# A change to a kernel

A Trainium2 kernel in raw Bass. Each change is traced through the code before it is run; then its result is given, and at the end why.

## The inputs

The reference program's inputs, by name, type and shape:

~~~text
x: float32 [8, 128, 512]
ctx_4096: float32 [8, 128, 512]
fside_Bx32xSxS2_0: float32 [8, 32, 128, 128]
mask_BxSxS2_bk0: bool [8, 128, 128]
L0_attn_up_w: float32 [128, 512]
L0_attn_gate_w: float32 [128, 512]
L0_attn_local_point: float32 [128]
L0_attn_local_approx_output: float32 [512, 128]
L0_attn_fuse_weight: float32 [512, 128, 6]
L0_attn_discount_factor: float32 [6]
L0_attn_ffn_gate_w: float32 [1248, 512]
L0_attn_ffn_up_w: float32 [1248, 512]
L0_attn_ffn_down_w: float32 [512, 1248]
L0_xattn_Wq: float32 [512, 4096]
L0_xattn_Wk: float32 [512, 4096]
L0_xattn_Wv: float32 [512, 4096]
L0_xattn_Wo: float32 [4096, 512]
L0_ffn_W_org: float32 [512, 512]
L0_ffn_lora_down: float32 [8, 512, 64]
L0_ffn_lora_up: float32 [8, 64, 512]
L0_ffn_lora_keys: float32 [8, 128]
L0_ffn_Wq: float32 [128, 512]
L1_attn_qkv_w: float32 [12288, 512]
L1_attn_out_w: float32 [512, 4096]
L1_attn_gate_w: float32 [4096, 512]
L1_attn_norm_w: float32 [4096]
L1_xattn_Wq: float32 [512, 512]
L1_xattn_Wk: float32 [512, 128]
L1_xattn_Wv: float32 [512, 128]
L1_xattn_Wo: float32 [512, 512]
L1_ffn_weight_q3: int8 [8192, 12]
L1_ffn_weight_norm: float32 [8192, 1]
L1_ffn_bias: float32 [512]
~~~

## The kernel

This version passes the check below. Parts that the changes do not touch are left out, as marked.

~~~python
import numpy as np
import concourse.bass as bass
from concourse import mybir
from contextlib import ExitStack
FP32 = mybir.dt.float32
F32R = mybir.dt.float32r
I32 = mybir.dt.int32
U8 = mybir.dt.uint8
ACT = mybir.ActivationFunctionType
ALU = mybir.AluOpType
AX = mybir.AxisListType
P = 128
B, S, D = 8, 128, 512
T = B * S
KC = D // P
HALF = T // 2
HB = B // 2
NSLOT, PIECE = 5, 1024
TAYLOR = 7
FG = 5
FPAD = FG * 256
# ... lines 22 to 32 stand in the diff
CONSTS_IN = ["identity", "local_point", "discount", "bias", "lora_keys", "lora_wq", "expert_rows", "norm_w",
             "one", "block_mask", "q3", "q3_norm"]
FFN_STEPS = [("F", 0), ("O", 0), ("F", 1), ("O", 1), ("F", 2), ("O", 2), ("F", 3), ("O", 3)]
L0X_STEPS = [("T", 0), ("F", 0), ("V", 0), ("T", 1), ("F", 1), ("O", 0), ("V", 1), ("T", 2), ("F", 2), ("O", 1),
             ("V", 2), ("T", 3), ("F", 3), ("O", 2), ("V", 3), ("F", 4), ("S", 0), ("O", 3), ("F", 5), ("F", 6),
             ("F", 7)]
L1A_STEPS = [("F", 0), ("V", 0), ("F", 1), ("O", 0), ("V", 1), ("F", 2), ("O", 1), ("V", 2), ("F", 3), ("O", 2),
             ("V", 3), ("F", 4), ("O", 3), ("F", 5), ("S", 0), ("F", 6), ("F", 7), ("F", 8), ("F", 9)]
def halves(engine, groups, half):
    last = groups - 1
# ... lines 43 to 48 left out
def starts(order, per):
    at, out = 0, {}
# ... lines 51 to 54 left out
PJ = starts(PJ_ORDER, PJ_PER)
HI = starts(PJ_ORDER, {k: v if k in ("ln", "l0x", "l1xv", "l1x", "l1f") else 0 for k, v in PJ_PER.items()})
OU = starts(OU_ORDER, OU_PER)
SC = dict(l0x=0, l1a=HG * B, l1x=2 * HG * B)
PV = dict(l0x=0, l1a=HG * B, l1x=2 * HG * B)
TP = dict(l0x=0, l1x=HG * B)
W_T, W_F, W_X, W_L = 0, 1, 1 + FG, 1 + FG + HG
SLOT = dict(
    taylor=[0] * 5,
    ffn=[1, 1, 1],
    l0x=[1 + FG, 1 + FG, 1 + FG, 1],
    l0f=[1 + FG + HG, 1 + FG + HG, 1 + FG + HG, 1 + HG, 1],
    l0f_up=2 + FG + HG,
    l1a=[3 + FG + HG, 2 + FG + HG, 2 + FG + HG, 2 + HG, 2],
    l1x=[3 + FG + 2 * HG, 2 + FG + 2 * HG, 2 + FG + 2 * HG, 2 + 2 * HG, 2 + HG],
    l1x_o=[3 + FG + 2 * HG, 3 + 2 * HG],
)
def build(nc, a):
    ctx = ExitStack()
    with ctx:
        def sb(name, shape, dt=FP32):
            return ctx.enter_context(nc.sbuf_tensor(name, shape, dt))
        def psum(name):
            return ctx.enter_context(nc.psum_tensor(name, [P, 512], FP32))
        def sem(name):
            return ctx.enter_context(nc.semaphore(name))
        RAW = sb("raw", [P, NSLOT, PIECE])
        WH = sb("w_hi", [P, NSLOT, PIECE], F32R)
        WL = sb("w_lo", [P, NSLOT, PIECE], F32R)
        X = sb("x", [P, B, D])
        XTH = sb("xt_hi", [P, KC, T], F32R)
        XTL = sb("xt_lo", [P, KC, T], F32R)
        with ExitStack() as shared:
            Y = shared.enter_context(nc.sbuf_tensor("y", [P, B, D], FP32))
            SQ = shared.enter_context(nc.sbuf_tensor("sumsq", [P, B, 256], FP32))
            G = shared.enter_context(nc.sbuf_tensor("gate", [P, 2, 512], FP32))
            F = shared.enter_context(nc.sbuf_tensor("silu", [P, 2, 512], FP32))
        CH = sb("ctx_hi", [P, KC, T], F32R)
        CL = sb("ctx_lo", [P, KC, T], F32R)
        NA = 3840
        AH = sb("act_hi", [P, NA], F32R)
        AL = sb("act_lo", [P, NA], F32R)
        with ExitStack() as shared:
# ... lines 98 to 112 stand in the diff
        ST = sb("bn_stats", [P, B, 6])
        MV = sb("bn_mean_var", [P, B, 2])
        VE = sb("var_eps", [P, B])
        SD = sb("std", [P, B])
        RS = sb("rstd", [P, B])
        LP = sb("local_point", [P, 1])
        DC = sb("discount", [P, 6])
        CE = sb("coef_exp", [P, 6])
        MX = sb("row_max", [P, 4, 4])
        NM = sb("neg_max", [P, 4, 4])
        SU = sb("row_sum", [P, 4, 2])
        SM = sb("row_sum_min", [P, 2])
        RC = sb("row_recip", [P, 8])
# ... lines 126 to 133 left out
        LSM = sb("lora_stats", [B, 4])
# ... lines 135 to 138 left out
        ONE = sb("one", [P, 1])
        BM = sb("block_mask", [P, GQ])
# ... lines 141 to 143 left out
        pj = [psum("pj0"), psum("pj1")]
        sc = [psum("sc0"), psum("sc1")]
        tp = psum("tp")
        pv = psum("pv")
        ou = [psum("ou0"), psum("ou1")]
        consts_in, x_in, fs_in, mask_in, out_done = sem("consts_in"), sem("x_in"), [sem("fs_in0"), sem("fs_in1")], sem("mask_in"), sem("out_done")
        dt_in = sem("dt_in")
        w_in = [sem(f"w_in{s}") for s in range(NSLOT)]
        w_scaled = sem("w_scaled")
        w_hi = [sem(f"w_hi{s}") for s in range(NSLOT)]
        w_ready = [sem(f"w_ready{s}") for s in range(NSLOT)]
        pool_gate, dve_gate = sem("pool_gate"), sem("dve_gate")
        c_in, c_hi, c_ready = [sem("c_in0"), sem("c_in1")], sem("c_hi"), sem("c_ready")
        passed = sem("passed")
        ln_stat, ln_aggr, ln_var, ln_std, ln_rstd, ln_x = (sem(n) for n in
            ("ln_stat", "ln_aggr", "ln_var", "ln_std", "ln_rstd", "ln_x"))
        pj_full, pj_hi, pj_done = sem("pj_full"), sem("pj_hi"), sem("pj_done")
        ou_full, x_done = sem("ou_full"), sem("x_done")
        sc_full, sc_done = sem("sc_full"), sem("sc_done")
        tp_full, pt_hi, tp_done = sem("tp_full"), sem("pt_hi"), sem("tp_done")
        pv_full, ct_hi, pv_done = sem("pv_full"), sem("ct_hi"), sem("pv_done")
        ce_ready, ta_u, ta_d, ta_k, ta_t, ta_hi, ta_lo = (sem(n) for n in
            ("ce_ready", "ta_u", "ta_d", "ta_k", "ta_t", "ta_hi", "ta_lo"))
        ff_sg, ff_g, ff_h, ff_hi, ff_lo = (sem(n) for n in ("ff_sg", "ff_g", "ff_h", "ff_hi", "ff_lo"))
        m_ready, fm_ready = sem("m_ready"), [sem("fm_ready0"), sem("fm_ready1")]
        sx_nm, sx_exp, sx_sm, sx_rc, sx_pn = (sem(n) for n in ("sx_nm", "sx_exp", "sx_sm", "sx_rc", "sx_pn"))
        lf_sum, lf_pe, lf_v, lf_a, lf_f, lf_hi, lf_lo = (sem(n) for n in
            ("lf_sum", "lf_pe", "lf_v", "lf_a", "lf_f", "lf_hi", "lf_lo"))
        y_zero, la_sg, la_f, la_hi, la_lo, la_sd, la_sdhi, la_sdlo, la_sq, la_sqa, la_gf, la_gfhi, la_gflo = (
# ... lines 173 to 180 stand in the diff
        def wslot(t, s, cols):
            return t[:, s, :].rearrange("p (c n) -> p c n", n=cols)
        def wpair(t, s, cols):
            return t[:, s:s + 2, :].rearrange("p s (c n) -> p (s c) n", n=cols)
        def qk(t, which, h):
            return t[:, (2 * which + h) * 512:(2 * which + h + 1) * 512]
        def vt(t, j):
            return t[:, 2048 + j * 256:2048 + (j + 1) * 256]
        def tile_a(t, n=0):
            return t[:, 3072 + n * 256:3328 + n * 256]
        def tile_b(t):
            return t[:, 3584:3840]
        def grp(t, m):
            return t[:, m * 512:(m + 1) * 512]
# ... lines 195 to 203 stand in the diff
        GT = [FSF[:, 0:256], FSF[:, 256:512]]
        SQT = [FSF[:, 512:768], FSF[:, 768:1024]]
        HF = [MF[:, 0:512], MF[:, 512:1024]]
        SG = PR[:, 0, :]
        def part(t, j):
            return t[:, j // 2, (j % 2) * 256:(j % 2 + 1) * 256]
        def score(j):
            return sc[j // 2][:, (j % 2) * 256:(j % 2 + 1) * 256]
        def turned_probs(j):
            return tp[:, (j % 2) * 256:(j % 2 + 1) * 256]
        def nth(base, i, per, j):
            return i * per + (base + j), (base + j) % 2
# ... lines 216 to 218 left out
        def _(sp):
            def load(s, k, src):
                if not isinstance(k, int) or k > 0:
                    sp.wait_ge(w_ready[s], k)
                sp.dma_start(RAW[:, s, :], src).then_inc(w_in[s], 16)
# ... lines 224 to 234 left out
            sp.dma_start(MI[:], a["mask"]).then_inc(mask_in, 16)
# ... lines 236 to 253 left out
            with sp.Fori(0, HG) as i:
                for s in range(4):
                    load(s, i + SLOT["l0x"][s], a["l0x_w"][bass.ds(i, 1), s].rearrange("a p n -> (a p) n"))
                for hf in range(2):
                    sp.wait_ge(sx_nm, i * B + (hf + 1) * HB)
                    sp.dma_start(FS[:, hf].rearrange("p b h s -> p (b h s)"),
                                 a["side"][bass.ds(i, 1), hf].rearrange("a p n -> (a p) n")).then_inc(fs_in[hf], 16)
# ... lines 261 to 288 left out
        def _(pool):
            def hold(*waits):
                for s, v in waits:
                    pool.wait_ge(s, v)
                pool.sem_inc(passed, 1)
            def split(s, k, free=None, scale=None):
# ... lines 295 to 300 left out
                pool.tensor_tensor(WL[:, s, :], RAW[:, s, :], f32(WH[:, s, :]), ALU.subtract).then_inc(w_ready[s], 1)
            def split_ctx(n):
                for c in range(KC):
                    src = FSF[:, (c % 2) * T:(c % 2 + 1) * T]
                    pool.wait_ge(c_in[c % 2], 16 * (2 * n + c // 2 + 1))
                    pool.tensor_tensor(CH[:, c, :], src, ONE[:].broadcast_to((P, T)), ALU.mult).then_inc(c_hi, 1)
                    pool.wait_ge(c_hi, KC * n + c + 1)
                    pool.tensor_tensor(CL[:, c, :], src, f32(CH[:, c, :]), ALU.subtract).then_inc(c_ready, 1)
            def scale_powers(s):
                for j in range(2):
                    m = 2 * (s - 1) + j
                    if 1 <= m < TAYLOR:
                        blk = RAW[:, s, j * 512:(j + 1) * 512]
                        pool.tensor_scalar(blk, blk, CE[:, m - 1:m], None, ALU.mult).then_inc(w_scaled, 1)
# ... lines 315 to 351 left out
            pool.wait_ge(ou_full, OU["l0f"] + 2 * B)
            with pool.Fori(0, HG) as i:
                for s, ahead in enumerate((8, 6, 0, 4)):
                    split(s, i + SLOT["l1a"][s], (pj_full, i * 20 + (PJ["l1a"] - ahead)))
                split(4, i + SLOT["l1a"][4], (ou_full, i * B + OU["l1a"]))
            if LAST < 5:
                return
            for s, ahead in enumerate((8, 6, 0, 4)):
                split(s, SLOT["l1x"][s], (pj_full, PJ["l1a"] + HG * 20 - ahead))
            split(4, SLOT["l1x"][4], (ou_full, OU["l1a"] + HG * B))
            pool.wait_ge(la_y, B)
# ... lines 363 to 380 stand in the diff
                (wh, wl), (xh, xl) = w, x
                pe.matmul(out, wh, xh, start=first, stop=False)
                pe.matmul(out, wh, xl, start=False, stop=False)
                return pe.matmul(out, wl, xh, start=False, stop=last)
            def pj_free(n):
                if not isinstance(n, int) or n >= 2:
                    pe.wait_ge(pj_done, n - 1)
# ... lines 388 to 390 left out
            def layer_norm(l):
                for b in range(B):
# ... lines 393 to 397 left out
                    last.then_inc(pj_full, 1)
                pe.wait_ge(pj_done, PJ[f"ln{l}"] + B)
            def project(fill, w, x, width=512):
                n, bank = fill
                pj_free(n)
                for c in range(KC):
                    last = mm3(pj[bank][:, 0:width], w(c), x(c), c == 0, c == KC - 1)
                last.then_inc(pj_full, 1)
            def both(ts, f):
                return tuple(f(t) for t in ts)
            XT, C, W, A = (XTH, XTL), (CH, CL), (WH, WL), (AH, AL)
# ... lines 409 to 559 left out
            def l1a_half(now, before):
                for kind, n in L1A_STEPS:
# ... lines 562 to 577 left out
                    elif kind == "S":
                        pe.wait_ge(la_lo, i * 16 + (hf * 8 + 6))
                        pe.wait_ge(sc_done, i * B + (SC["l1a"] + hf * HB + 2))
# ... lines 581 to 586 left out
                    elif kind == "V":
# ... lines 588 to 590 left out
                        pe.wait_ge(pv_done, t + (PV["l1a"] + 1))
# ... lines 592 to 595 left out
                        last.then_inc(pv_full, 1)
# ... lines 597 to 607 left out
            pe.wait_ge(la_sqa, HG * B + 2)
# ... lines 609 to 623 left out
            for hf in range(2):
                if hf:
                    pe.wait_ge(kr_lo, 1)
                for m, bank in enumerate((sc[0], sc[1], ou[0], ou[1])):
                    for c in range(KC):
                        w = both(W, lambda t: wpair(t, 2, 512)[:, c, m * P:(m + 1) * P])
                        last = mm3(bank[:], w, wide(C, hf)(c), c == 0, c == KC - 1)
                last.then_inc(kr_full, 1)
# ... lines 632 to 642 stand in the diff
                    if u == 0:
                        pe.wait_ge(kx_ready, i * 16 + (2 * (m // 2) + 2))
                    pe.wait_ge(lx_exp, i * 16 + (m + 1))
                    r = slice(64 * u, 64 * u + 64)
                    mm3(sc[bank][:], both(A, lambda t: q1(t, c)[r, bb * S:(bb + 1) * S]),
# ... lines 648 to 700 stand in the diff
            pe.wait_ge(w_deq, 1)
            for c in range(KC):
                n, bank = nth(PJ["l1f"], 0, 0, c)
                pj_free(n)
                for o in range(KC):
                    last = pe.transpose(pj[bank][:, o * P:(o + 1) * P], RAW[:, 0:2, :].rearrange("p s (o i) -> p (s o) i", i=512)[:, o, c * P:(c + 1) * P], IDN[:])
                last.then_inc(pj_full, 1)
            layer_norm(5)
            for b in range(B):
                n, bank = nth(OU["l1f"], 0, 0, b)
# ... lines 711 to 715 left out
        def _(act):
            def hi(fill, dst, src, scale=1.0):
                act.wait_ge(pj_full, fill[0] + 1)
                act.activation(dst, src, ACT.Copy, scale=scale).then_inc(pj_hi, 1)
# ... lines 720 to 725 left out
            act.sem_inc(lx_exp, 2)
            act.sem_inc(la_sq, 1)
            act.wait_ge(consts_in, 16 * len(CONSTS))
            act.activation(CE[:], DC[:], ACT.Exp, scale=-1.0).then_inc(ce_ready, 1)
            layer_norm(0)
            for hf in range(2):
                if hf:
                    act.wait_ge(ou_full, OU["taylor"] + HB)
                for m in range(TAYLOR):
                    act.wait_ge(ta_t, hf * TAYLOR + m + 1)
                    act.activation(grp(AH, m), TY[3 * (m % 2)], ACT.Copy).then_inc(ta_hi, 1)
            def ffn_half(now, before):
                for kind, f in FFN_STEPS:
                    if kind == "F" and now:
# ... lines 740 to 742 left out
                        if f % 2 == 0:
                            act.wait_ge(pj_full, n + 1)
                            act.wait_ge(pj_done, n)
                            act.activation(SG, pj[bank][:], ACT.Sigmoid).then_inc(ff_sg, 1)
                        else:
                            act.wait_ge(pj_done, n + 1)
                            if j == 0:
                                act.wait_ge(ou_full, i * B + (OU["ffn"] + hf * HB - HB))
                            act.activation(grp(AH, 2 * hf + j), HF[j], ACT.Copy).then_inc(ff_hi, 1)
# ... lines 752 to 755 left out
            def l0x_half(now, before):
                for kind, n in L0X_STEPS:
# ... lines 758 to 764 left out
                    def exps(j):
                        act.wait_ge(sx_nm, i * B + (hf * HB + j + 9))
                        for h in range(2):
                            p = part(PR, j)[:, h * S:(h + 1) * S]
                            last = act.activation(p, p, ACT.Exp, bias=NM[:, j, h:h + 1], accum_out=SU[:, j, h:h + 1])
                        last.then_inc(sx_exp, 1)
                    if kind == "F":
                        fill = nth(PJ["l0x"], i, 16, hf * 8 + n)
# ... lines 773 to 794 left out
            act.activation(LS[:], sc[1][0:B, 0:E], ACT.Exp, bias=LSM[:, 1:2], scale=P ** -0.5,
                           accum_out=LSM[:, 2:3]).then_inc(lf_a, 1)
            for hf in range(2):
                if hf:
                    act.wait_ge(ou_full, OU["l0f"] + B + HB)
                for e in range(KC):
                    n, bank = nth(PJ["l0f"], 0, 0, hf * 4 + e)
                    act.wait_ge(pj_done, n + 1)
                    act.activation(grp(AH, e), TY[bank], ACT.Copy).then_inc(lf_hi, 1)
# ... lines 804 to 807 left out
            def l1a_half(now, before):
                def tile_hi(i, hf, j):
                    t = i * B + (hf * HB + j)
                    act.wait_ge(sc_done, t + (SC["l1a"] + 3))
                    act.wait_ge(pv_full, t + (PV["l1a"] - 1))
                    act.activation(tile_a(AH, j % 2), part(PR, j), ACT.Copy).then_inc(la_sdhi, 1)
                def fill_hi(i, hf, f):
                    x = f if f < 4 else f - 2
                    act.wait_ge(pj_done, i * 20 + (PJ["l1a"] + hf * 10 + f + 1))
                    dst = qk(AH, f // 2, f % 2) if f < 4 else vt(AH, f - 6)
                    act.activation(dst, F[:, x % 2, 0:dst.shape[1]], ACT.Copy).then_inc(la_hi, 1)
                for kind, n in L1A_STEPS:
# ... lines 820 to 826 left out
                    if kind == "F":
                        m, bank = nth(PJ["l1a"], i, 20, hf * 10 + n)
                        act.wait_ge(pj_full, m + 1)
                        if n in (4, 5):
                            act.wait_ge(pv_done, i * B + (PV["l1a"] + hf * HB + 1))
                            act.activation(G[:, n - 4, :], pj[bank][:], ACT.Sigmoid).then_inc(la_sg, 1)
                        else:
# ... lines 834 to 836 left out
                            act.activation(F[:, x % 2, 0:w], pj[bank][:, 0:w], ACT.Sigmoid).then_inc(la_sg, 1)
# ... lines 838 to 844 left out
                    else:
                        bank = n % 2
                        act.wait_ge(pv_full, t + (PV["l1a"] + 1))
                        act.wait_ge(la_sqa, t + 1)
                        act.activation(SQT[bank], pv[:, 0:256], ACT.Square).then_inc(la_sq, 1)
                        act.wait_ge(pv_done, t + (PV["l1a"] + 2))
                        act.wait_ge(ou_full, t + OU["l1a"])
                        act.activation(tile_b(AH), GT[bank], ACT.Copy).then_inc(la_gfhi, 1)
                        if n < 2:
                            tile_hi(i, hf, n + 2)
            halves(act, HG, l1a_half)
            act.wait_ge(la_v, 1)
            act.activation(SSD[:], SS[:], ACT.Sqrt).then_inc(la_a, 1)
# ... lines 858 to 869 stand in the diff
                    last = act.activation(CH[:, m, hf * HALF:(hf + 1) * HALF], bank[:], ACT.Copy)
# ... lines 871 to 900 stand in the diff
                fill = nth(PJ["l1f"], 0, 0, c)
                hi(fill, wpair(WH, 0, 512)[:, c, :], pj[fill[1]][:])
            layer_norm(5)
        @block.vector
        def _(dve):
            def lo(fill, hi_at, dst, src, hi_part, scale=None):
                dve.wait_ge(pj_hi, hi_at + 1)
                if scale is None:
                    dve.tensor_tensor(dst, src, f32(hi_part), ALU.subtract).then_inc(pj_done, 1)
                else:
                    dve.scalar_tensor_tensor(dst, src, scale, f32(hi_part), ALU.mult, ALU.subtract).then_inc(pj_done, 1)
# ... lines 912 to 914 left out
            def layer_norm(l):
                if l == 4:
                    dve.wait_ge(la_y, B)
                elif l:
                    dve.wait_ge(x_done, OU[{1: "l0x", 2: "l0f", 3: "l1a", 5: "l1f"}[l]])
# ... lines 920 to 929 left out
                dve.reciprocal(RS[:], SD[:]).then_inc(ln_rstd, 1)
                dve.wait_ge(ln_rstd, l + 1)
                def turned(b):
                    n, bank = nth(PJ[f"ln{l}"], 0, 0, b)
                    at = (slice(None), slice(None), slice(b * S, (b + 1) * S))
                    lo((n, bank), HI[f"ln{l}"] + b, XTL[at], pj[bank][:].rearrange("p (c s) -> p c s", c=KC), XTH[at])
                for b in range(B):
                    if b >= 2:
                        dve.wait_ge(pj_full, PJ[f"ln{l}"] + b - 1)
                    dve.tensor_scalar(PR[:, b % 2, :], X[:, b, :], MV[:, b, 0:1], RS[:, b:b + 1],
                                      ALU.subtract, ALU.mult).then_inc(ln_x, 1)
# ... lines 941 to 943 left out
            def dequantise():
# ... lines 945 to 969 left out
                step(dve.tensor_scalar(wf, wf, 1.0 / 7.0, None, ALU.mult))
                step(dve.tensor_tensor(wg, wg, QN2[:].unsqueeze(2).broadcast_to((P, 64, 32)), ALU.mult))
                dve.tensor_tensor(wg, wg, norm.unsqueeze(2).broadcast_to((P, 64, 32)), ALU.subtract).then_inc(w_deq, 1)
            dve.sem_inc(sc_done, 2)
            dve.sem_inc(tp_done, 2)
            dve.sem_inc(pv_done, 1)
# ... lines 976 to 981 stand in the diff
                up, delta, keep = TY[0], TY[1], TY[2]
                n0, bank0 = nth(PJ["taylor"], 0, 0, 2 * hf)
                dve.wait_ge(pj_full, n0 + 1)
                if hf:
                    dve.wait_ge(ta_lo, TAYLOR)
                dve.tensor_copy(up, pj[bank0][:]).then_inc(ta_t, 1)
                dve.wait_ge(pj_full, n0 + 2)
                dve.wait_ge(ta_t, hf * TAYLOR + 1)
                dve.tensor_scalar(delta, pj[1 - bank0][:], LP[:], None, ALU.subtract).then_inc(ta_d, 1)
                dve.wait_ge(ta_d, hf + 1)
                dve.tensor_scalar(keep, delta, -2.5, None, ALU.is_ge).then_inc(pj_done, 1)
                dve.wait_ge(pj_done, n0 + 1)
                dve.scalar_tensor_tensor(keep, delta, 2.5, keep, ALU.is_le, ALU.mult).then_inc(pj_done, 1)
                for m in range(TAYLOR):
                    if m + 1 < TAYLOR:
                        src, dst = TY[3 * (m % 2)], TY[3 * ((m + 1) % 2)]
# ... lines 998 to 1000 left out
                        if m + 1 == 5:
                            dve.tensor_tensor(dst, src, delta, ALU.mult).then_inc(ta_k, 1)
                            dve.wait_ge(ta_k, hf + 1)
                            dve.tensor_tensor(dst, dst, keep, ALU.mult).then_inc(ta_t, 1)
                        else:
                            dve.tensor_tensor(dst, src, delta, ALU.mult).then_inc(ta_t, 1)
                    dve.wait_ge(ta_hi, hf * TAYLOR + m + 1)
                    dve.tensor_tensor(grp(AL, m), TY[3 * (m % 2)], f32(grp(AH, m)), ALU.subtract).then_inc(ta_lo, 1)
# ... lines 1009 to 1011 left out
            def ffn_half(now, before):
                def chunk_lo(i, hf, j):
                    dve.wait_ge(ff_hi, i * 4 + (2 * hf + j + 1))
                    g = 2 * hf + j
                    dve.tensor_tensor(grp(AL, g), HF[j], f32(grp(AH, g)), ALU.subtract).then_inc(ff_lo, 1)
                for kind, f in FFN_STEPS:
                    if kind == "F" and now:
# ... lines 1019 to 1021 left out
                        if f % 2 == 0:
                            dve.wait_ge(ff_sg, i * 4 + (2 * hf + j + 1))
                            dve.wait_ge(pj_done, n)
                            dve.tensor_tensor(HF[j], pj[bank][:], SG, ALU.mult).then_inc(pj_done, 1)
                            if j:
                                chunk_lo(i, hf, 0)
                        else:
                            dve.wait_ge(pj_full, n + 1)
                            dve.wait_ge(pj_done, n)
                            dve.tensor_tensor(HF[j], HF[j], pj[bank][:], ALU.mult).then_inc(pj_done, 1)
# ... lines 1032 to 1044 left out
            def l0x_half(now, before):
                def biased_max(i, hf, j):
# ... lines 1047 to 1050 left out
                    for h in range(2):
                        last = dve.tensor_tensor_reduce(
                            out=part(PR, j)[:, h * S:(h + 1) * S], in0=score(j)[:, h * S:(h + 1) * S],
                            in1=FS[:, hf, j, h, :], scale=1.0, scalar=-3e38, op0=ALU.add, op1=ALU.max,
                            accum_out=MX[:, j, h:h + 1])
# ... lines 1056 to 1068 left out
                for kind, n in L0X_STEPS:
# ... lines 1070 to 1076 left out
                    if kind == "F":
                        fill = nth(PJ["l0x"], i, 16, hf * 8 + n)
                        at = i * 16 + (HI["l0x"] + hf * 8 + n)
# ... lines 1080 to 1146 left out
            def l1a_half(now, before):
                def fill_lo(i, hf, f):
                    x = f if f < 4 else f - 2
                    at = (lambda t: qk(t, f // 2, f % 2)) if f < 4 else (lambda t: vt(t, f - 6))
                    dve.wait_ge(la_hi, i * 16 + (hf * 8 + x + 1))
                    dve.tensor_tensor(at(AL), F[:, x % 2, 0:at(AL).shape[1]], f32(at(AH)), ALU.subtract).then_inc(la_lo, 1)
                def decayed(i, hf, j):
# ... lines 1154 to 1156 left out
                    dve.wait_ge(sc_full, i * B + (SC["l1a"] + hf * HB + 2 * (j // 2) + 2))
                    dve.tensor_tensor(part(PR, j), score(j), DT[:], ALU.mult).then_inc(sc_done, 1)
                def tile_lo(i, hf, j):
                    t = i * B + (hf * HB + j)
                    dve.wait_ge(la_sdhi, t + 1)
                    dve.tensor_tensor(tile_a(AL, j % 2), part(PR, j), f32(tile_a(AH, j % 2)),
                                      ALU.subtract).then_inc(la_sdlo, 1)
                for kind, n in L1A_STEPS:
# ... lines 1165 to 1171 left out
                    if kind == "F":
                        m, bank = nth(PJ["l1a"], i, 20, hf * 10 + n)
                        dve.wait_ge(la_sg, m + (1 - PJ["l1a"]))
                        if n in (4, 5):
                            g = G[:, n - 4, :]
                            dve.tensor_scalar(g, g, NW[:, bass.ds(i * 2 + (n - 4), 1)], None, ALU.mult).then_inc(pj_done, 1)
                        else:
                            x = n if n < 4 else n - 2
                            w = 512 if n < 4 else 256
                            dve.tensor_tensor(F[:, x % 2, 0:w], F[:, x % 2, 0:w], pj[bank][:, 0:w],
                                              ALU.mult).then_inc(pj_done, 1)
# ... lines 1183 to 1192 left out
                    elif kind == "V":
                        bank, b = n % 2, hf * HB + n
                        dve.wait_ge(la_sq, t + 2)
                        dve.tensor_tensor(GT[bank].rearrange("p (h s) -> p h s", h=2),
                                          pv[:, 0:256].rearrange("p (h s) -> p h s", h=2),
                                          G[:, :, n * S:(n + 1) * S], ALU.mult).then_inc(pv_done, 1)
                        dve.tensor_tensor(SQ[:, b, :], SQ[:, b, :], SQT[bank], ALU.add).then_inc(la_sqa, 1)
                        dve.wait_ge(la_gfhi, t + 1)
                        dve.tensor_tensor(tile_b(AL), GT[bank], f32(tile_b(AH)), ALU.subtract).then_inc(la_gflo, 1)
                        if n < 2:
                            tile_lo(i, hf, n + 2)
                    else:
                        m, bank = nth(OU["l1a"], i, B, hf * HB + n)
                        add_output(m, bank, Y[:, hf * HB + n, :])
            halves(dve, HG, l1a_half)
            dve.wait_ge(la_ss, 1)
            dve.tensor_scalar(SS[:], tp[:, 0:B], 1.0 / (2 * HG * P), EPS, ALU.mult, ALU.add).then_inc(la_v, 1)
            dve.wait_ge(la_a, 1)
            dve.reciprocal(YR[:], SSD[:]).then_inc(la_v, 1)
            dve.wait_ge(la_v, 2)
            for b in range(B):
                dve.scalar_tensor_tensor(X[:, b, :], Y[:, b, :], YR[:, b:b + 1], X[:, b, :],
# ... lines 1215 to 1230 stand in the diff
                at = slice(hf * HALF, (hf + 1) * HALF)
                for m, bank in enumerate((sc[0], sc[1], ou[0], ou[1])):
                    last = dve.tensor_tensor(CL[:, m, at], bank[:], f32(CH[:, m, at]), ALU.subtract)
# ... lines 1234 to 1241 stand in the diff
                    dve.tensor_reduce(MX[:, bank, :], sc[bank][:].rearrange("p (h s) -> p h s", h=GQ),
# ... lines 1243 to 1278 stand in the diff
            for c in range(KC):
                fill = nth(PJ["l1f"], 0, 0, c)
                lo(fill, HI["l1f"] + c, wpair(WL, 0, 512)[:, c, :], pj[fill[1]][:], wpair(WH, 0, 512)[:, c, :])
            layer_norm(5)
            for b in range(B):
                dve.tensor_tensor(X[:, b, :], X[:, b, :], BIAS[:], ALU.add).then_inc(bias_added, 1)
            for b in range(B):
                n, bank = nth(OU["l1f"], 0, 0, b)
# ... lines 1287 to 1290 left out
def blocks(w):
    return w.reshape(-1, P, w.shape[-1]).transpose(1, 0, 2)
def kernel(**inputs):
# ... lines 1294 to 1303 left out
    for dst, src in zip(fp, (g[L0 + "ffn_gate_w"], g[L0 + "ffn_up_w"], g[L0 + "ffn_down_w"].T)):
# ... lines 1305 to 1309 left out
    def square(w):
        return blocks(w).reshape(P, 2, PIECE).transpose(1, 0, 2)
    ffn = np.stack([in_cols(fp[0]), in_cols(fp[1]), out_rows(fp[2])], 1)
    X0 = "L0_xattn_"
    l0x = np.stack([in_cols(g[X0 + n].T) for n in ("Wq", "Wk", "Wv")] + [out_rows(g[X0 + "Wo"])], 1)
    F0 = "L0_ffn_"
    l0f = np.concatenate([square(g[F0 + "W_org"].T),
                          square(g[F0 + "lora_down"].transpose(1, 0, 2).reshape(D, E * R)),
                          square(g[F0 + "lora_up"].reshape(E * R, D))])
    qkv = g[L1 + "qkv_w"].reshape(2 * HG, 3, P, D).transpose(1, 0, 2, 3).reshape(3, 2 * HG * P, D)
    l1a = np.stack([in_cols(qkv[n]) for n in range(3)] + [in_cols(g[L1 + "gate_w"]), out_rows(g[L1 + "out_w"].T)], 1)
    X1 = "L1_xattn_"
# ... lines 1322 to 1328 stand in the diff
    slope = (1.0 / 2.0 ** (8.0 / 32)) ** (np.arange(32) + 1.0) * (1.0 - 1 / (32 - 1 + 1e-05) + 1e-05)
    diff = np.arange(S)[None, :] - np.arange(S)[:, None]
    decay = np.where(diff >= 0, np.exp(-slope[:, None, None] * np.maximum(diff, 0)), 0.0).astype(np.float32)
    decay = decay.reshape(HG, 2, P, S).transpose(0, 2, 1, 3).reshape(HG, P, 256)
    experts = (np.arange(E * R)[None, :] // R == np.arange(E)[:, None]).astype(np.float32)
    arrays = dict(
        x=g["x"], ctx_t=g["ctx_4096"].reshape(T, KC, P).transpose(1, 2, 0), side=side,
        mask=g["mask_BxSxS2_bk0"].view(np.int32).transpose(1, 0, 2),
        taylor_w=tw, ffn_w=ffn, l0x_w=l0x, l0f_w=l0f, l1a_w=l1a, l1x_w=l1x,
        identity=np.eye(P, dtype=np.float32), local_point=g[L0 + "local_point"].reshape(P, 1),
        discount=np.broadcast_to(g[L0 + "discount_factor"], (P, 6)),
        bias=np.broadcast_to(g["L1_ffn_bias"], (P, D)), lora_keys=g[F0 + "lora_keys"].T,
# ... lines 1341 to 1354 left out
~~~

## The check

Each version is built for the chip and then run in the instruction-level simulator with its race detector on. The run must end, and the outputs must be finite and agree with the reference within bounds. A version can fail by a data race, a semaphore race, a deadlock, NaN or inf, wrong values, a read of memory that it has not written, or a refusal by the build. The simulator fills memory that was never written with NaN and refuses most reads of bytes that still belong to an earlier tile. The race detector takes semaphore waits and drains, with what follows from them, as order. Queue order serves between TensorE's matmuls and transposes, except in the row-tile case below; on another engine it does not order a compute instruction's write after an earlier compute instruction's read, whatever the distance. It also counts as data races, when nothing orders them, two engines on one PSUM bank and 32-partition quadrant, reads included; two matmuls from different row tiles of one tiling mode into one bank and quadrant; and two Pool instructions in which different Q7 cores both read or both write the same 16 partitions, the cores being counted from each operand's start partition. A wait on an engine's compute instruction covers its earlier compute instructions. Most reads of SBUF or PSUM bytes last written under another tensor's name are refused, padding included.

## Change 1, to the kernel above

~~~diff
--- before.py
+++ after.py
@@ -22,11 +22,10 @@
 HG = 16
 E, R = 8, 64
 KVH, GQ, HD = 8, 4, 16
-VW = HD + 2
 EPS = 1e-5
 MASKED = 1e30
 LAST = 9
-PJ_PER = dict(ln=B, taylor=4, ffn=FG * 8, l0x=HG * 16, l0f=8, l1a=HG * 20, l1xv=B, l1x=4 * 6, l1f=4)
+PJ_PER = dict(ln=B, taylor=4, ffn=FG * 8, l0x=HG * 16, l0f=8, l1a=HG * 20, l1xv=B, l1x=4 * KC, l1f=4)
 PJ_ORDER = ["ln0", "taylor", "ffn", "ln1", "l0x", "ln2", "l0f", "ln3", "l1a", "ln4", "l1xv", "l1x", "l1f", "ln5"]
 OU_PER = dict(taylor=B, ffn=FG * B, l0x=HG * B, l0f=2 * B, l1a=HG * B, l1x=B, l1f=B)
 OU_ORDER = ["taylor", "ffn", "l0x", "l0f", "l1a", "l1x", "l1f"]
@@ -98,15 +97,17 @@
             FS = shared.enter_context(nc.sbuf_tensor("side", [P, 2, HB, 2, S], FP32))
         KXH = sb("keys_hi", [P, 2, 512], F32R)
         KXL = sb("keys_lo", [P, 2, 512], F32R)
-        M = sb("mask_bias", [P, B, S])
+        with ExitStack() as shared:
+            M = shared.enter_context(nc.sbuf_tensor("mask_bias", [P, B, S], FP32))
+            MI = shared.enter_context(nc.sbuf_tensor("mask_int", [P, B, S // 4], I32))
+            QI = shared.enter_context(nc.sbuf_tensor("q3_int", [P, 4, 64, 3], I32))
+        VP = sb("values_padded", [P, 2, PIECE], F32R)
         PR = sb("probs", [P, 2, 512])
         DT = sb("decay", [P, 256])
         IDN = sb("identity", [P, P])
-        MI = sb("mask_int", [P, B, S // 4], I32)
         BIAS = sb("bias", [P, D])
         Q3 = sb("q3_packed", [P, 4, 16 * 3], I32)
         QN = sb("q3_norm", [P, 4, 16])
-        QI = sb("q3_int", [P, 4, 64, 3], I32)
         QT = sb("q3_tmp", [P, 4, 64], I32)
         QU = sb("q3_tmp2", [P, 4, 64], I32)
         QN2 = sb("q3_norm2", [P, 64])
@@ -173,8 +174,9 @@
             sem(n) for n in ("y_zero", "la_sg", "la_f", "la_hi", "la_lo", "la_sd", "la_sdhi", "la_sdlo", "la_sq",
                              "la_sqa", "la_gf", "la_gfhi", "la_gflo"))
         la_ss, la_v, la_a, la_y = sem("la_ss"), sem("la_v"), sem("la_a"), sem("la_y")
-        v_ones, kr_full, kr_hi, kr_lo, kx_ready, lx_max, lx_nm, lx_exp, lx_rc, lx_on = (sem(n) for n in
-            ("v_ones", "kr_full", "kr_hi", "kr_lo", "kx_ready", "lx_max", "lx_nm", "lx_exp", "lx_rc", "lx_on"))
+        pads_zero, pad_ready, on_done, lx_pn = (sem(n) for n in ("pads_zero", "pad_ready", "on_done", "lx_pn"))
+        kr_full, kr_hi, kr_lo, kx_ready, lx_max, lx_nm, lx_exp, lx_rc, lx_on = (sem(n) for n in
+            ("kr_full", "kr_hi", "kr_lo", "kx_ready", "lx_max", "lx_nm", "lx_exp", "lx_rc", "lx_on"))
         dq, w_deq, bias_added = sem("dq"), sem("w_deq"), sem("bias_added")
         def f32(ap):
             return ap.bitcast(FP32)
@@ -195,9 +197,10 @@
         def q1(t, c):
             return t[:, c * 256:(c + 1) * 256]
         V1 = 1024
-        PT1 = V1 + B * KVH * VW
+        PT1 = V1 + B * P
         ON1 = PT1 + 1024
-        ONT = M[:, :, :].rearrange("p (r c) s -> p r (c s)", r=2)
+        SUMS = SU[:, :, :].rearrange("p a b -> p (a b)")
+        PADS = [(WH[:, 4, :], WL[:, 4, :]), (VP[:, 0, :], VP[:, 1, :])]
         FSF = FS[:, :, :, :, :].rearrange("p a b h s -> p (a b h s)")
         TY = [FSF[:, n * 512:(n + 1) * 512] for n in range(4)]
         MF = M[:, :, :].rearrange("p b s -> p (b s)")
@@ -363,18 +366,43 @@
             split_ctx(1)
             for s in range(2):
                 split(2 + s, SLOT["l1x_o"][s], (kr_full, 2))
+            pool.wait_ge(pj_full, PJ["l1xv"] + B)
+            for pads in PADS:
+                pool.wait_ge(w_deq, 1)
+                for t in pads:
+                    pool.memset(f32(t), 0.0).then_inc(pads_zero, 1)
+            pool.wait_ge(pads_zero, 4)
+            pool.wait_ge(pj_done, PJ["l1xv"] + B)
             pool.wait_ge(kr_lo, 2)
             with pool.Fori(0, 4) as i:
-                for bb in range(2):
-                    for c in range(KC):
-                        n = bb * KC + c
+                def pad_values(bb):
+                    hold((pv_full, i * 16 + (PV["l1x"] + 8 * bb - 8)))
+                    for t, pad in zip((AH, AL), PADS[bb]):
+                        src = f32(t[:, bass.ds(i * 256 + (V1 + bb * P), P)]).rearrange("p (k w) -> p k w", w=HD)
+                        pool.tensor_tensor(pad.rearrange("p (k w) -> p k w", w=P)[:, :, 0:HD], src,
+                                           ONE[:].unsqueeze(2).broadcast_to((P, KVH, HD)), ALU.mult).then_inc(pad_ready, 1)
+                def block_keys(n, part):
+                    t, kx = ((CH, KXH), (CL, KXL))[part]
+                    if part == 0:
                         hold((sc_full, i * 16 + (SC["l1x"] + 2 * n - 2)))
-                        for t, kx in ((CH, KXH), (CL, KXL)):
-                            keys = f32(t[:, c, bass.ds(i * 256 + bb * S, S)])
-                            pool.tensor_tensor(kx[:, n % 2, :].rearrange("p (j s) -> p j s", j=GQ),
-                                               keys.unsqueeze(1).broadcast_to((P, GQ, S)),
-                                               BM[:].unsqueeze(2).broadcast_to((P, GQ, S)),
-                                               ALU.mult).then_inc(kx_ready, 1)
+                    keys = f32(t[:, n % KC, bass.ds(i * 256 + n // KC * S, S)])
+                    pool.tensor_tensor(kx[:, n % 2, :].rearrange("p (j s) -> p j s", j=GQ),
+                                       keys.unsqueeze(1).broadcast_to((P, GQ, S)),
+                                       BM[:].unsqueeze(2).broadcast_to((P, GQ, S)), ALU.mult).then_inc(kx_ready, 1)
+                block_keys(0, 0)
+                block_keys(0, 1)
+                block_keys(1, 0)
+                block_keys(1, 1)
+                pad_values(0)
+                for m in range(16):
+                    hold((lx_rc, i * 16 + (m + 1)))
+                    p = PR[:, m % 2, :].rearrange("p (h s) -> p h s", h=GQ)
+                    pool.tensor_tensor(p, p, RC[:, m % 2 * GQ:(m % 2 + 1) * GQ].unsqueeze(2).broadcast_to((P, GQ, S)),
+                                       ALU.mult).then_inc(lx_pn, 1)
+                    if m // 2 + 2 < 8:
+                        block_keys(m // 2 + 2, m % 2)
+                    if m == 6:
+                        pad_values(1)
         @block.tensor
         def _(pe):
             def mm3(out, w, x, first=True, last=True):
@@ -632,11 +660,12 @@
             for s in (0, 1):
                 ready(s, SLOT["l1x"][s])
             with pe.Fori(0, 4) as i:
+                pe.wait_ge(on_done, i * 2 + 1)
                 for c4 in range(KC):
                     w = lambda c: both(W, lambda t: wpair(t, 0, 512)[:, c, c4 * P:(c4 + 1) * P])
                     x = lambda c: both(XT, lambda t: t[:, c, bass.ds(i * 256, 256)])
-                    project(nth(PJ["l1x"], i, 6, c4), w, x, 256)
-                pe.wait_ge(pj_done, i * 6 + (PJ["l1x"] + 4))
+                    project(nth(PJ["l1x"], i, KC, c4), w, x, 256)
+                pe.wait_ge(pj_done, i * KC + (PJ["l1x"] + KC))
                 def scores(m):
                     bb, c, u = m // 8, m // 2 % 4, m % 2
                     n, bank = nth(SC["l1x"], i, 16, m)
@@ -648,53 +677,40 @@
                         both((KXH, KXL), lambda t: t[r, (m // 2) % 2, :])).then_inc(sc_full, 1)
                 def transposes(m):
                     n, bank = nth(TP["l1x"], i, 16, m)
-                    pe.wait_ge(lx_exp, i * 16 + (m + 3))
+                    pe.wait_ge(lx_pn, i * 16 + (m + 1))
                     pe.wait_ge(tp_done, n + 2)
                     for h in range(GQ):
                         last = pe.transpose(tp[:, h * S:(h + 1) * S], PR[:, bank, h * S:(h + 1) * S], IDN[:])
                     last.then_inc(tp_full, 1)
                 def values(m):
-                    bb, c, u = m // 8, m // 2 % 4, m % 2
+                    bb, k = m // 8, m % 8
                     n, bank = nth(TP["l1x"], i, 16, m)
+                    if k == 0:
+                        pe.wait_ge(pad_ready, i * 4 + (2 * bb + 2))
                     pe.wait_ge(tp_done, n + 3)
-                    if u == 0:
-                        pe.wait_ge(pv_done, i * 8 + (PV["l1x"] + m // 2 + 1))
-                    at = V1 + (2 * c + u) * VW
-                    for h in range(GQ):
-                        col = (GQ * u + h) * VW
-                        last = mm3(pv[:, col:col + VW],
-                                   both(A, lambda t: t[:, PT1 + bank * 512 + h * S:PT1 + bank * 512 + (h + 1) * S]),
-                                   both(A, lambda t: t[:, bass.ds(i * (2 * KVH * VW) + (at + bb * KVH * VW), VW)]))
-                    last.then_inc(pv_full, 1)
-                def turn(bb):
-                    n, bank = nth(PJ["l1x"], i, 6, 4 + bb)
-                    pe.wait_ge(pv_done, i * 8 + (PV["l1x"] + 4 * bb + 5))
-                    pj_free(n)
-                    for c in range(KC):
-                        last = pe.transpose(pj[bank][:, c * P:(c + 1) * P], ONT[:, bb, c * P:(c + 1) * P], IDN[:])
-                    last.then_inc(pj_full, 1)
+                    mm3(pj[bb][:], tuple(t[:, 112 * k:112 * k + P] for t in PADS[bb]),
+                        both(A, lambda t: t[:, PT1 + bank * 512:PT1 + (bank + 1) * 512]),
+                        k == 0, k == 7).then_inc(pv_full, 1)
                 def output(bb):
                     n, bank = nth(OU["l1x"], i, 2, bb)
-                    pe.wait_ge(pj_done, i * 6 + (PJ["l1x"] + 5 + bb))
+                    pe.wait_ge(on_done, i * 2 + (2 + bb))
                     ou_free(n)
                     for c in range(KC):
                         last = mm3(ou[bank][:], both(A, lambda t: t[:, ON1 + c * P:ON1 + (c + 1) * P]),
                                    wrows(2)(c), c == 0, c == KC - 1)
                     last.then_inc(ou_full, 1)
                 scores(0)
+                scores(1)
                 for m in range(16):
-                    if m < 15:
-                        scores(m + 1)
+                    if m + 2 < 16:
+                        scores(m + 2)
                     transposes(m)
                     if m:
                         values(m - 1)
-                    if m == 10:
-                        turn(0)
-                    if m == 12:
+                    if m == 11:
                         pe.wait_ge(w_ready[3], SLOT["l1x_o"][1] + 1)
                         output(0)
                 values(15)
-                turn(1)
                 output(1)
             if LAST < 6:
                 return
@@ -858,12 +874,9 @@
             if LAST < 5:
                 return
             layer_norm(4)
-            act.wait_ge(v_ones, 2)
             for b in range(B):
                 fill = nth(PJ["l1xv"], 0, 0, b)
-                at = V1 + b * KVH * VW
-                hi(fill, AH[:, at:at + KVH * VW].rearrange("p (k w) -> p k w", w=VW)[:, :, 0:HD],
-                   pj[fill[1]][:, 0:P].rearrange("p (k w) -> p k w", w=HD))
+                hi(fill, AH[:, V1 + b * P:V1 + (b + 1) * P], pj[fill[1]][:, 0:P])
             for hf in range(2):
                 act.wait_ge(kr_full, hf + 1)
                 for m, bank in enumerate((sc[0], sc[1], ou[0], ou[1])):
@@ -871,30 +884,32 @@
                 last.then_inc(kr_hi, 1)
             with act.Fori(0, 4) as i:
                 for c in range(KC):
-                    fill = nth(PJ["l1x"], i, 6, c)
+                    fill = nth(PJ["l1x"], i, KC, c)
                     hi(fill, q1(AH, c), pj[fill[1]][:, 0:256])
                 def exps(m):
                     n, bank = nth(0, i, 16, m)
                     act.wait_ge(lx_nm, n + 1)
                     for h in range(GQ):
+                        at = bank * GQ + h
                         last = act.activation(PR[:, bank, h * S:(h + 1) * S], sc[bank][:, h * S:(h + 1) * S], ACT.Exp,
-                                              bias=NM[:, bank, h:h + 1], scale=HD ** -0.5)
+                                              bias=NM[:, bank, h:h + 1], scale=HD ** -0.5,
+                                              accum_out=SUMS[:, at:at + 1])
                     last.then_inc(lx_exp, 1)
-                def turned(bb):
-                    fill = nth(PJ["l1x"], i, 6, 4 + bb)
+                def heads(bb):
+                    act.wait_ge(pv_full, i * 16 + (PV["l1x"] + 8 * bb + 8))
                     act.wait_ge(ou_full, i * 2 + (OU["l1x"] + bb))
-                    hi(fill, AH[:, ON1:ON1 + 512], pj[fill[1]][:])
+                    act.activation(AH[:, ON1:ON1 + 512], pj[bb][:], ACT.Copy).then_inc(lx_on, 1)
                 exps(0)
                 for m in range(16):
                     n, bank = nth(TP["l1x"], i, 16, m)
+                    if m < 15:
+                        exps(m + 1)
                     act.wait_ge(tp_full, n + 1)
                     act.wait_ge(pv_full, i * 16 + (PV["l1x"] + m - 1))
                     act.activation(AH[:, PT1 + bank * 512:PT1 + (bank + 1) * 512], tp[:], ACT.Copy).then_inc(pt_hi, 1)
-                    if m < 15:
-                        exps(m + 1)
-                    if m == 10:
-                        turned(0)
-                turned(1)
+                    if m == 9:
+                        heads(0)
+                heads(1)
             if LAST < 6:
                 return
             for c in range(KC):
@@ -976,6 +991,7 @@
             dve.sem_inc(sx_nm, B)
             dve.sem_inc(la_lo, 2)
             dve.sem_inc(la_sqa, 2)
+            dve.sem_inc(on_done, 1)
             dve.wait_ge(x_in, 32)
             layer_norm(0)
             for hf in range(2):
@@ -1215,16 +1231,11 @@
                                          ALU.mult, ALU.add).then_inc(la_y, 1)
             if LAST < 5:
                 return
-            dve.wait_ge(la_y, B)
-            dve.memset(f32(AH[:, V1:PT1]), 1.0).then_inc(v_ones, 1)
-            dve.memset(f32(AL[:, V1:PT1]), 0.0).then_inc(v_ones, 1)
             layer_norm(4)
-            dve.wait_ge(v_ones, 2)
             for b in range(B):
                 fill = nth(PJ["l1xv"], 0, 0, b)
-                at = V1 + b * KVH * VW
-                vcols = lambda t: t[:, at:at + KVH * VW].rearrange("p (k w) -> p k w", w=VW)[:, :, 0:HD]
-                lo(fill, HI["l1xv"] + b, vcols(AL), pj[fill[1]][:, 0:P].rearrange("p (k w) -> p k w", w=HD), vcols(AH))
+                vcols = lambda t: t[:, V1 + b * P:V1 + (b + 1) * P]
+                lo(fill, HI["l1xv"] + b, vcols(AL), pj[fill[1]][:, 0:P], vcols(AH))
             dequantise()
             for hf in range(2):
                 dve.wait_ge(kr_hi, hf + 1)
@@ -1234,8 +1245,8 @@
                 last.then_inc(kr_lo, 1)
             with dve.Fori(0, 4) as i:
                 for c in range(KC):
-                    fill = nth(PJ["l1x"], i, 6, c)
-                    lo(fill, i * 6 + (HI["l1x"] + c), q1(AL, c), pj[fill[1]][:, 0:256], q1(AH, c))
+                    fill = nth(PJ["l1x"], i, KC, c)
+                    lo(fill, i * KC + (HI["l1x"] + c), q1(AL, c), pj[fill[1]][:, 0:256], q1(AH, c))
                 def row_max(m):
                     n, bank = nth(SC["l1x"], i, 16, m)
                     dve.wait_ge(sc_full, n + 1)
@@ -1243,36 +1254,35 @@
                                       axis=AX.X, op=ALU.max).then_inc(lx_max, 1)
                     dve.wait_ge(lx_max, i * 16 + (m + 1))
                     dve.tensor_scalar(NM[:, bank, :], MX[:, bank, :], -HD ** -0.5, None, ALU.mult).then_inc(lx_nm, 1)
-                def heads(k):
-                    out = pv[:, 0:2 * GQ * VW].rearrange("p (h w) -> p h w", w=VW)
-                    dve.wait_ge(pv_full, i * 16 + (PV["l1x"] + 2 * k + 2))
-                    dve.reciprocal(RC[:], out[:, :, HD]).then_inc(lx_rc, 1)
-                    dve.wait_ge(lx_rc, i * 8 + (k + 1))
-                    dve.tensor_tensor(ONT[:, k // 4, (k % 4) * P:(k % 4 + 1) * P].rearrange("p (h w) -> p h w", w=HD),
-                                      out[:, :, 0:HD], RC[:].unsqueeze(2).broadcast_to((P, 2 * GQ, HD)),
-                                      ALU.mult).then_inc(pv_done, 1)
-                def turned(bb):
-                    fill = nth(PJ["l1x"], i, 6, 4 + bb)
-                    lo(fill, i * 6 + (HI["l1x"] + 4 + bb), AL[:, ON1:ON1 + 512], pj[fill[1]][:], AH[:, ON1:ON1 + 512])
+                def row_recip(m):
+                    dve.wait_ge(lx_exp, i * 16 + (m + 3))
+                    at = slice(m % 2 * GQ, (m % 2 + 1) * GQ)
+                    dve.reciprocal(RC[:, at], SUMS[:, at]).then_inc(lx_rc, 1)
+                def turned_lo(m):
+                    n, bank = nth(TP["l1x"], i, 16, m)
+                    dve.wait_ge(pt_hi, n + 1)
+                    at = slice(PT1 + bank * 512, PT1 + (bank + 1) * 512)
+                    dve.tensor_tensor(AL[:, at], tp[:], f32(AH[:, at]), ALU.subtract).then_inc(tp_done, 1)
+                def heads(bb):
+                    dve.wait_ge(lx_on, i * 2 + (bb + 1))
+                    at = slice(ON1, ON1 + 512)
+                    dve.tensor_tensor(AL[:, at], pj[bb][:], f32(AH[:, at]), ALU.subtract).then_inc(on_done, 1)
                 def add(bb):
                     n, bank = nth(OU["l1x"], i, 2, bb)
                     add_output(n, bank, X[:, bass.ds(i * 2 + bb, 1), :].rearrange("p a d -> p (a d)"))
                 row_max(0)
                 for m in range(16):
-                    n, bank = nth(TP["l1x"], i, 16, m)
                     if m < 15:
                         row_max(m + 1)
-                    dve.wait_ge(pt_hi, n + 1)
-                    at = slice(PT1 + bank * 512, PT1 + (bank + 1) * 512)
-                    dve.tensor_tensor(AL[:, at], tp[:], f32(AH[:, at]), ALU.subtract).then_inc(tp_done, 1)
-                    if m and m % 2 == 0:
-                        heads(m // 2 - 1)
+                    row_recip(m)
+                    if m:
+                        turned_lo(m - 1)
                     if m == 10:
-                        turned(0)
+                        heads(0)
                     if m == 13:
                         add(0)
-                heads(7)
-                turned(1)
+                turned_lo(15)
+                heads(1)
                 add(1)
             if LAST < 6:
                 return
@@ -1322,7 +1332,8 @@
     wk = np.repeat(g[X1 + "Wk"].reshape(D, KVH, 1, HD), GQ, 2).reshape(D, D)
     wv = np.zeros((D, 256), np.float32)
     wv[:, :P] = g[X1 + "Wv"]
-    l1x = np.concatenate([square(g[X1 + "Wq"]), square(wk), blocks(wv).reshape(1, P, PIECE), square(g[X1 + "Wo"])])
+    wo = g[X1 + "Wo"].reshape(KVH, GQ, HD, D).transpose(1, 0, 2, 3).reshape(D, D)
+    l1x = np.concatenate([square(g[X1 + "Wq"]), square(wk), blocks(wv).reshape(1, P, PIECE), square(wo)])
     side = g["fside_Bx32xSxS2_0"].reshape(2, HB, HG, 2, S, S).transpose(2, 0, 4, 1, 3, 5).reshape(HG, 2, P, 1024)
     q3 = g["L1_ffn_weight_q3"].reshape(D, 16 * 12).view(np.int32).reshape(4, P, 48).transpose(1, 0, 2)
     q3n = g["L1_ffn_weight_norm"].reshape(4, P, 16).transpose(1, 0, 2)
~~~

### Trace

1. Hunks in order.
 - Constants: `VW` goes; `PJ_PER["l1x"]` goes from 24 to 16.
 - Allocation: `M`, `MI`, `QI` in one closed stack, then `VP` [P,2,1024].
 - Semaphores: `pads_zero`, `pad_ready`, `on_done`, `lx_pn` in, `v_ones` out.
 - Views: `PT1`=2048, `ON1`=3072, `SUMS` over `SU`, `PADS` over slot 4 and `VP`; `ONT` out.
 - Pool: four memsets, `pad_values`, split `block_keys`, normalisation of `PR` in place.
 - PE: wait on `on_done`, 4 fills per trip, scores two ahead, `values` accumulating in `pj[bb]`, `turn` removed.
 - Act: packed V, `accum_out`, `exps` before the copy, `heads`.
 - DVE: `on_done` pre-increment, packed V, `row_recip`, `turned_lo`, `heads`.
 - Host: rows of `Wo` permuted.

2. Space. `M` 4096 + `MI` 1024 + `QI` 3072 = 8192 bytes; `VP` is 2*1024*4 = 8192 and takes over those bytes. All three were allocated before, so there is no growth. `ON1`+512 = 3584, below 3840. About 109 semaphores, below the 256 on the core, of which some are reserved.

3. Does anything still use the bytes under `VP`? `ONT`, the late user of `M`, is gone, and the printed uses of `HF` are in the ffn phase. `QI` belongs to `dequantise`, whose last instruction increments `w_deq`. Pool has `pool.wait_ge(w_deq, 1)` before each pair of memsets. DVE reaches that point after all of l0x and ffn, so its earlier reads are covered. Both halves of `VP` are memset in full under its own name, so PE never reads old-name bytes. The mask conversion lines are left out; they belong to l0x.

4. Slot 4 of `WH`/`WL`: its last readers are the l1xv matmuls. `pool.wait_ge(pj_full, PJ["l1xv"] + B)` waits for 676, which is all of them. The later key projection uses `wpair(t, 2, 512)`, and l1f uses slots 0 and 1. Can Pool block for ever on `w_deq`? DVE runs `dequantise` after the l1xv lows, before the key part; it needs nothing Pool issues later.

5. V without the memsets. Act writes `AH[:, V1+b*P:...]` after `pj_full`, so every earlier PE read of `AH` is over. DVE writes `AL` after `pj_hi`. The removed `la_y` wait is still inside DVE's `layer_norm(4)`. Pool reads V after `pj_done` 676, which covers both halves.

6. Pad geometry. Head k is written at 128k..128k+15. PE reads 112k..112k+127, so head k falls on columns 16k..16k+15. For k=7 the window is 784..911, the values are at 896, and the previous block ends at 783. For k=0 the next block starts at 128, just outside. Each matmul therefore adds only to output partitions 16k..16k+15, and `k == 0` starts the group over all 128 partitions. The result is [(kv head, w), (g, s)]. The host's `transpose(1, 0, 2, 3)` gives `Wo` block g with rows k*16+w, matching `ON1 + c*P`. Values agree.

7. Counts of fills. Bases: l1a 340, ln4 660, l1xv 668, l1x 676, l1f 692, all even. With 4 fills per trip, i=3 ends at 692. `HI` advances by `i * KC` and only the q copies increment `pj_hi` there. Consistent.

8. Is `pj` free when used as an accumulator? PE waits `pj_done` i*4+680 before `scores`, so the q reads are done. `on_done` starts at 1; i=0 needs 1, i=1 needs 3, i=3 needs 7, which is both `heads` of the trip before. So the projection does not overwrite a bank still read. What of l1f, where `pj_free(693)` needs only 692? PE queue order has `output(1)` first, and that waited for `on_done` 9, the last read of `pj[1]`. Closed there.

9. Bank pairs: Act reads `pj[bb]` in `heads` after `pv_full` 256+16i+8bb+8, DVE after `lx_on`. Meanwhile PE writes only `pj[1]` when bb=0. `scores` keep row tile u in `sc[u]`, since bank = m%2, so consecutive scores from different row tiles use different banks. PSUM needs guarding per bank and quadrant, according to the Trainium skill's PSUM page; these accesses satisfy that.

10. `PR` bank. `exps(m+1)` now comes before the wait for transposes(m). It writes bank (m+1)%2, last read by transposes(m-1), whose `tp_full` Act awaited a trip earlier. At m=0 of i=1, both transposes 14 and 15 were awaited. Pool's in-place write waits `lx_rc` 16i+m+1, itself after `lx_exp` 16i+m+3 (2 plus m+1 exps), and transposes wait `lx_pn`. Ordered throughout.

11. `SUMS`: does `exps(m)` overwrite sums not yet read? It waits `lx_nm` of row_max(m), issued on DVE after row_recip(m-2), so that read is covered. `RC`: row_recip(m) waits exps(m), which followed `tp_full` of m-2, which followed Pool's normalisation m-2. `MX`/`NM`: row_max(m) waits score m, which waited exps(m-2). These hold over the trip boundary too.

12. `KXH`/`KXL`: block n waits `sc_full` 16i+256+2n-2. n=0 means scores 0..13 of the trip before, the last using buffer 0. n=2 at m=0 needs scores 0 and 1. The 16 increments come in order n, part; score 2n needs 2n+2. The last block, 7, comes at m=10 and 11, and `scores(14)` at PE m=12 needs 16.

13. Pads across trips: `pad_values(0)` at i=1 waits `pv_full` 264, values 0..7 of i=0. `pad_values(1)` waits 272, all 16. `pad_ready` reaches 2 then 4, matching i*4+2bb+2. The zero parts are waited with `pads_zero` 4.

14. `PT1` and `ON1`. Act's copy m waits `pv_full` up to values(m-2). `turned_lo` waits `pt_hi`; values(m) waits `tp_done` n+3, with 2 pre-incremented, so its own low part. `heads(bb)` waits `ou_full` i*2+OU+bb, the output before it, before overwriting `ON1`.

15. Deadlock, trip by hand.
 - m=0: scores 0, 1; row_max 0; exps 0; row_max 1; row_recip 0; Pool norm 0; PE scores(2), transposes 0; Act exps 1, copy 0.
 - DVE m=1: row_max 2 has its score, recip 1, turned_lo(0); PE scores(3), transposes 1 with `tp_done` met, values 0.
 - m=8 to 11: transposes 8, then values 7; Act m=9 needs `pv_full` 8, copies, does heads(0); DVE m=10 turned_lo(9), heads(0); PE m=11 output(0) needs `on_done` 2i+2. DVE add(0) is at 13.
 - Pool m=8 needs 10 scores, issued by PE at m=7.
 - End: transposes 15, turned_lo(15), values(15), heads(1), output(1), add(1).
 No cycle.

16. Operands: Pool touches only SBUF, with all operands from partition 0. `ONE[:].unsqueeze(2)` broadcasts to (P,8,16). The matmul takes 128 stationary and 512 moving columns, one bank. The pads are F32R; the rounded high and low parts times one are unchanged, and zeros are exact.

17. No fault was found in the printed lines. The riskiest new access is `pj[bb]` as an accumulator beside the fill ring, closed by `pe.wait_ge(on_done, i * 2 + 1)` and, at the end, by `output(1)`'s wait. Next is `VP` over `M`/`MI`/`QI`, closed by `w_deq`. The forecast is a pass, with the residual risk in the lines left out.

Verdict before the run: it passes the check (chance of passing: 87 in 100).

### Result

The version passed the check.

## Why change 1 passed

A near version failed with a data race:

~~~text
RaceCondition: Single-core race (core 0)
WRITE(values_padded) without proper synchronization with prior op READ(keys_hi) which is PE instruction #13492, but this WRITE is only synchronized with PE instructions through #13482.
Prior Instruction I-4492 :  PE Matmult out=[dt.float32@sc0_set:[[512, 128], [1, 512]]] in=[dt.float32r@keys_hi_set:[[1024, 64], [1, 512]], dt.float32r@act_lo_set+128:[[3840, 64], [1, 128]]] start_tensor_calc=False stop_tensor_calc=True tile_size=(64, 128) tile_position=(0, 0)  update:S[sc_full]++1
[cut]
~~~

From that version to this one:

~~~diff
--- before.py
+++ after.py
@@ -96,17 +96,17 @@
         with ExitStack() as shared:
             FS = shared.enter_context(nc.sbuf_tensor("side", [P, 2, HB, 2, S], FP32))
-        with ExitStack() as shared:
-            VP = shared.enter_context(nc.sbuf_tensor("values_padded", [P, 2, PIECE], F32R))
         KXH = sb("keys_hi", [P, 2, 512], F32R)
         KXL = sb("keys_lo", [P, 2, 512], F32R)
-        M = sb("mask_bias", [P, B, S])
+        with ExitStack() as shared:
+            M = shared.enter_context(nc.sbuf_tensor("mask_bias", [P, B, S], FP32))
+            MI = shared.enter_context(nc.sbuf_tensor("mask_int", [P, B, S // 4], I32))
+            QI = shared.enter_context(nc.sbuf_tensor("q3_int", [P, 4, 64, 3], I32))
+        VP = sb("values_padded", [P, 2, PIECE], F32R)
         PR = sb("probs", [P, 2, 512])
         DT = sb("decay", [P, 256])
         IDN = sb("identity", [P, P])
-        MI = sb("mask_int", [P, B, S // 4], I32)
         BIAS = sb("bias", [P, D])
         Q3 = sb("q3_packed", [P, 4, 16 * 3], I32)
         QN = sb("q3_norm", [P, 4, 16])
-        QI = sb("q3_int", [P, 4, 64, 3], I32)
         QT = sb("q3_tmp", [P, 4, 64], I32)
         QU = sb("q3_tmp2", [P, 4, 64], I32)
@@ -369,4 +369,5 @@
             pool.wait_ge(pj_full, PJ["l1xv"] + B)
             for pads in PADS:
+                pool.wait_ge(w_deq, 1)
                 for t in pads:
                     pool.memset(f32(t), 0.0).then_inc(pads_zero, 1)
~~~

The risk is where `VP` gets its bytes. Leaving a closed `ExitStack` frees its bytes for the next tensors. Here `M`, `MI` and `QI` take 4096 + 1024 + 3072 = 8192 bytes per partition, and `VP`, allocated next, takes 8192.

The printed uses of `M` are those of `HF` in the ffn phase. By its name `QI` belongs to `dequantise`, whose lines that would use it are left out and which ends with `.then_inc(w_deq, 1)`. Pool runs `pool.wait_ge(w_deq, 1)` before the memsets, so the old uses are over, and every byte of `VP` is written under its own name first. No printed line uses `M`, `MI` or `QI` in the `l1x` loop, since `ONT` is gone.

The near version closed the stack around `VP` itself, just before `KXH` and `KXL` (4096 + 4096 bytes), so the padded values and the blocked keys shared bytes while both were live. The message shows this: WRITE(values_padded) against READ(keys_hi) by PE #13492, a `sc0` matmul, with the write synchronised only through #13482. `pad_values` waits on `pv_full`, which does not cover the scores issued ahead. That the write is one in `pad_values` is likely; the message does not name it. Even ordered, the two tensors would overwrite each other; that outcome was not run.

The deciding rule comes from the code (closed stacks give up their bytes) and the message (such a write needs proper synchronization with the prior read).

On a chip. No chip run of this version is shown, and a pass in the simulator leaves that open.

The trace in hindsight. The forecast was right. Steps 2 and 3 decided it: they place `VP` over `M`, `MI` and `QI`, and close the reuse with `w_deq`. Step 12 separately orders the reuse of `KXH` and `KXL`. Step 3 rests partly on the mask conversion lines left out, and its coverage argument names only DVE's own reads; ACT's reads of `HF` are covered too, since `chunk_lo` waits on `ff_hi`. The "About 109 semaphores" in step 2 is an estimate. The pass settles, for the simulator, the doubt about the left-out users of `M`, `MI` and `QI`, and the deadlock question of step 15.

To carry over. When a new buffer takes bytes by way of a closed allocation scope, list which tensors sit on those bytes on both sides of it and check that none is live in the same loop. Then find the wait that ends the last old use before the first new write.
